# A change to a kernel

A Trainium2 kernel in raw Bass. Each change is traced through the code before it is run; then its result is given, and at the end why.

## The inputs

From the reference program:

~~~python
kernel_name = 'mk_gnn_preln_d2_gnn_r8_844b83'
~~~

The reference program's inputs, by name, type and shape:

~~~text
x: float32 [6250, 512]
src: int32 [100000]
dst: int32 [100000]
edge_attr_8: float32 [100000, 8]
L0_gnn_W: float32 [512, 512]
L0_gnn_b: float32 [512]
L0_gnn_w_att_src: float32 [8, 64]
L0_gnn_w_att_dst: float32 [8, 64]
L1_gnn_W_self: float32 [512, 512]
L1_gnn_W_neigh: float32 [512, 512]
L1_gnn_bias: float32 [512]
L1_gnn_gamma: float32 [512]
L1_gnn_beta: float32 [512]
~~~

## The kernel

This version passes the check below. Parts that the changes do not touch are left out, as marked.

~~~python
import concourse.bass as bass
from concourse import mybir
from contextlib import ExitStack
F32 = mybir.dt.float32
F32R = mybir.dt.float32r
BF16 = mybir.dt.bfloat16
I32 = mybir.dt.int32
ALU = mybir.AluOpType
ACT = mybir.ActivationFunctionType
AX = mybir.AxisListType
N_NODES, N_EDGES, DIM, HEADS = 6250, 100000, 512, 8
HEAD_DIM = DIM // HEADS
P = 128
KC = DIM // P
NT = -(-N_NODES // P)
LAST_ROWS = N_NODES - (NT - 1) * P
CHUNKS = P // HEADS
TILES = -(-N_EDGES // (P * CHUNKS)) * CHUNKS
TPC = TILES // CHUNKS
CHUNK = TPC * P
PAIRS = TILES // 2
LAST_PAIR = (N_EDGES - 1) // (2 * P)
ROWS = TILES // 8
ROW_EDGES = 8 * P
FULL_ROWS = N_EDGES // ROW_EDGES
REST = N_EDGES - FULL_ROWS * ROW_EDGES
FULL_TILES = N_EDGES // P
BUCKETS = NT + 1
PAD_DST = 8000
BIG = 1e38
EPS = 1e-5
SLOPE = 0.2
RING = 8
WEIGHED, WORK = 5, 3
AHEAD = 2
GW = 2 * DIM
EW = HEADS + 1
COUNT_STEPS, PLACE_STEPS = 8, 17
CODE = 512
def wait(eng, sem, value):
    if not (isinstance(value, int) and value <= 0):
        eng.wait_ge(sem, value)
def ring(buf, u, depth, width):
    return buf[:, bass.ds((u % depth) * width, width)]
def gnn_kernel(nc, x, src, dst, dist, w0t, b0, att_src, att_dst, wst, wnt, bias, gamma, beta, out):
    h_tab = nc.dram_tensor("h_tab", (NT * P, DIM), F32).ap()
    es_tab = nc.dram_tensor("es_tab", (NT * P, HEADS), F32).ap()
    x1_tab = nc.dram_tensor("x1_tab", (NT * P, DIM), F32).ap()
    h1_tab = nc.dram_tensor("h1_tab", (NT * P, DIM), F32).ap()
    dst_tab = nc.dram_tensor("dst_tab", (TILES * P, 1), I32).ap()
    src_tab = nc.dram_tensor("src_tab", (TILES * P, 1), I32).ap()
    dist_tab = nc.dram_tensor("dist_tab", (TILES * P, HEADS), F32).ap()
    ctx = ExitStack()
    with ctx:
        def sb(name, shape, dt=F32):
            return ctx.enter_context(nc.sbuf_tensor(name, shape, dt))
        def sem(name):
            return ctx.enter_context(nc.semaphore(name))
# ... lines 59 to 61 left out
        iota_f = sb("iota_f", [P, P])
        first_i = sb("first_i", [P, NT + 1], I32)
        first_f = sb("first_f", [P, NT + 1])
# ... lines 65 to 73 left out
        dst_e = sb("dst_e", [P, TILES])
# ... lines 75 to 80 left out
        hn = [sb(f"hn{k}", [P, DIM]) for k in range(2)]
# ... lines 82 to 92 left out
        rdeg = sb("rdeg", [P, NT])
# ... lines 94 to 97 left out
        bnd_f = sb("bnd_f", [1, 64])
        code_f = sb("code_f", [1, 64])
        code = sb("code", [1, 64], I32)
        iod = [sb(f"iod{k}", [P, P]) for k in range(2)]
        oh_b = sb("oh_b", [P, 2 * P], BF16)
        ohT_b = sb("ohT_b", [P, 2 * P], BF16)
        red = sb("red", [P, 2 * HEADS])
        oh_first = [sb(f"oh_first{t}", [P, P]) for t in range(2)]
        oh_rest = [sb(f"oh_rest{t}", [P, P]) for t in range(2)]
        ohr_first = [sb(f"ohr_first{t}", [P, P], F32R) for t in range(2)]
        ohr_rest = [sb(f"ohr_rest{t}", [P, P], F32R) for t in range(2)]
# ... lines 109 to 118 left out
        r9 = [sb(f"r9{k}", [P, EW]) for k in range(2)]
        rr = [sb(f"rr{k}", [P, EW]) for k in range(2)]
        with nc.sbuf_tensor("edf", [P, 2 * CHUNK], F32) as edf:
            pass
        with nc.sbuf_tensor("msg", [P, WEIGHED * GW], F32) as msg:
# ... lines 124 to 129 left out
        ps = [ctx.enter_context(nc.psum_tensor(f"bank{b}", [P, 512], F32)) for b in range(8)]
# ... lines 131 to 163 left out
        st_in = [sem(f"st_in{k}") for k in range(2)]
        eg_in = [sem(f"eg_in{k}") for k in range(2)]
        es_mv = [sem(f"es_mv{k}") for k in range(2)]
        d_iod = sem("d_iod"); d_oh = sem("d_oh"); d_tr = sem("d_tr"); d_cp = sem("d_cp"); d_mm = sem("d_mm")
        d_red = sem("d_red"); d_add = sem("d_add"); d_zero = sem("d_zero")
        t_tr = sem("t_tr"); t_cp = sem("t_cp"); t_x = sem("t_x"); t_v = sem("t_v"); t_pe = sem("t_pe")
        t_bt = sem("t_bt"); t_z = sem("t_z"); t_e = sem("t_e"); t_ex = sem("t_ex"); t_co = sem("t_co")
        g_in = [sem(f"g_in{k}") for k in range(RING)]
        in0 = sem("in0"); idx0 = sem("idx0"); msg0 = sem("msg0"); iod0 = sem("iod0")
        hot_f0 = sem("hot_f0"); hot_a0 = sem("hot_a0"); hot_b0 = sem("hot_b0")
        done_f0 = sem("done_f0"); done_a0 = sem("done_a0"); done_b0 = sem("done_b0")
        xl = [sem(f"xl{k}") for k in range(2)]
        x1_out = [sem(f"x1_out{k}") for k in range(2)]
        h1_out = [sem(f"h1_out{k}") for k in range(2)]
        f_r9 = sem("f_r9"); f_rr = sem("f_rr"); f_w = sem("f_w"); f_x1 = sem("f_x1"); f_st = sem("f_st")
        f_mv = sem("f_mv"); f_sd = sem("f_sd"); f_rs = sem("f_rs"); f_nm = sem("f_nm"); f_h1 = sem("f_h1")
        in1 = sem("in1"); idx1 = sem("idx1"); hi1 = sem("hi1"); lo1 = sem("lo1"); iod1 = sem("iod1")
        hot_f1 = sem("hot_f1"); hot_a1 = sem("hot_a1"); hot_b1 = sem("hot_b1")
        done_f1 = sem("done_f1"); done_a1 = sem("done_a1"); done_b1 = sem("done_b1")
        hl = [sem(f"hl{k}") for k in range(2)]
# ... lines 184 to 196 left out
        def part_of_coef(first, n):
            return coef[:, first:first + n]
# ... lines 199 to 211 left out
        def disorder(eng):
            eng.wait_ge(o_flag, 1)
            c = eng.value_load(flag[0:1, 0:1], min_val=0, max_val=N_EDGES)
            return eng.snap(c)
        def sort_tiles(eng, body):
            body(0, P)
            with eng.Fori(1, FULL_TILES) as t:
                body(t, P)
            body(FULL_TILES, N_EDGES - FULL_TILES * P)
        def bounds(eng, d):
            c = eng.value_load(code[0:1, bass.ds(d, 1)], min_val=0, max_val=LAST_PAIR * CODE + LAST_PAIR)
            lo = nc.s_assert_within(c // CODE, 0, LAST_PAIR, skip_runtime_bounds_check_because="a count of pairs")
            hi = nc.s_assert_within(c % CODE, 0, LAST_PAIR, skip_runtime_bounds_check_because="a count of pairs")
            return eng.snap(lo), eng.snap(hi)
        def rest_of(eng, lo, hi, body):
            with eng.If(lo < hi):
                with eng.Fori(lo + 1, hi + 1) as u:
                    body(u)
                eng.nop()
            eng.nop()
        def second_then_rest(eng, lo, hi, second, between, body, after=None, last=None):
            second_pair = nc.s_assert_within(lo + 1, 1, LAST_PAIR, skip_runtime_bounds_check_because="lo < hi")
            with eng.If(lo < hi):
                second(second_pair)
                eng.nop()
            between()
            with eng.If(lo < hi):
                if after:
                    after(second_pair)
                with eng.If(lo + 1 < hi):
                    with eng.Fori(lo + 2, hi + 1) as u:
                        body(u)
                    eng.nop()
                if last:
                    last(hi)
                eng.nop()
            eng.nop()
        def node_tiles(eng, body, peeled=2):
            for d in range(peeled):
                body(d, d % 2)
            with eng.Fori(peeled // 2, NT // 2 - 1) as j:
                body(2 * j, 0)
                body(2 * j + 1, 1)
            for d in range(NT - 3, NT):
                body(d, d % 2)
        def tiles_by_two(eng, body):
            body(0, 0, 0)
            body(1, 1, 0)
            with eng.Fori(1, NT // 2) as j:
                body(2 * j, 0, j)
                body(2 * j + 1, 1, j)
            body(NT - 1, 0, NT // 2)
        def from_tile(d, first):
            return not isinstance(d, int) or d >= first
        def in_tiles(d):
            return not isinstance(d, int) or 0 <= d < NT
        def tile_done(eng, d, lo, done_f, done_b):
            eng.wait_ge(done_f, d)
            eng.wait_ge(done_b, lo + WORK)
        def slot_free(eng, firsts, u, done_f, done_b):
            wait(eng, done_f, firsts)
            wait(eng, done_b, u)
        @block.sync
        def _(sp):
            def edge_rows(part, of, width, signal, skip=0):
                n, rest = FULL_ROWS * ROW_EDGES * width, REST * width - skip
                sp.dma_start(part[0:FULL_ROWS, :],
                             of[skip:n + skip].rearrange("(r e) -> r e", r=FULL_ROWS)).then_inc(signal, 16)
                sp.dma_start(part[FULL_ROWS:FULL_ROWS + 1, 0:rest],
                             of[n + skip:n + skip + rest].rearrange("(r e) -> r e", r=1)).then_inc(signal, 16)
            sp.wait_ge(padded, 5)
            edge_rows(dst_c, dst, 1, o_in)
# ... lines 284 to 288 left out
            def edge_loads(dst, src, dist):
                edge_rows(src_c, src, 1, s_ec)
                edge_rows(dist_c, dist.rearrange("e h -> (e h)"), HEADS, s_dist)
                for row, of in ((row_b0, b0), (row_as, att_src), (row_ad, att_dst)):
                    load_row(row, of, s_row)
                for c in range(CHUNKS):
                    n = min(CHUNK, N_EDGES - c * CHUNK)
                    sp.dma_start(dst_s[c * HEADS:(c + 1) * HEADS, 0:n],
                                 dst[c * CHUNK:c * CHUNK + n].rearrange("(a n) -> a n", a=1)
                                 .to_broadcast([HEADS, n])).then_inc(s_ds, 16)
            def load_row(row, of, signal):
                sp.dma_start(row[:, :], of.rearrange("(a n) -> a n", a=1).to_broadcast([P, DIM])).then_inc(signal, 16)
            def column(of, t, n):
                return of[bass.ds(t * P, n)].rearrange("(p a) -> p a", a=1)
            def feed_count(t, n):
                sp.wait_ge(c_v[0], COUNT_STEPS * t + 1)
                sp.dma_start(dst_col[0:n, :], column(dst, t, n)).then_inc(c_in[0], 16)
            def feed_place(t, n):
                for q in range(3):
                    wait(sp, c_o[q], 16 * t)
                sp.wait_ge(c_v[1], PLACE_STEPS * t + 1)
                sp.dma_start(dst_col[0:n, :], column(dst, t, n)).then_inc(c_in[1], 16)
                sp.dma_start(src_col[0:n, :], column(src, t, n)).then_inc(c_src, 16)
                sp.dma_start(dist_col[0:n, :], dist[bass.ds(t * P, n), :]).then_inc(c_dist, 16)
# ... lines 313 to 327 left out
            def store(i, k):
                sp.wait_ge(a_h, i + 1)
                sp.dma_start(h_tab[bass.ds(i * P, P), :], ho[k][:, :]).then_inc(h_out[k], 16)
                sp.wait_ge(a_es, i + 1)
                sp.dma_start(es_tab[bass.ds(i * P, P), :], es_st[k][:, :]).then_inc(es_out[k], 16)
            def load(i, k, n=P):
                sp.wait_ge(a_h0, i - 1)
                sp.dma_start(xt[k][0:n, :], x[bass.ds(i * P, n), :]).then_inc(x_in[k], 16)
# ... lines 336 to 345 left out
            def hand(j, k):
                sp.dma_start(st_i[k][:, :], src_g[:, bass.ds(j * CHUNKS, CHUNKS)]).then_inc(st_in[k], 16)
            def move(j, k, n):
                sp.wait_ge(eg_in[k], 16 * CHUNKS * (n + 1))
                sp.dma_start(es_all[:, bass.ds(j * P, P)], es_r[k][:, :]).then_inc(es_mv[k], 16)
# ... lines 351 to 392 left out
            def place(t, n):
                pool.wait_ge(c_v[1], PLACE_STEPS * (t + 1))
                pool.wait_ge(c_src, 16 * (t + 1))
                pool.wait_ge(c_dist, 16 * (t + 1))
                pool.sem_inc(p_go, 1)
                for q, (tab, col) in enumerate(((dst_tab, dst_col), (src_tab, src_col), (dist_tab, dist_col))):
                    pool.indirect_dma_start(tab, bass.IndirectOffsetOnAxis(ap=place_i, axis=0), col,
                                            None).then_inc(c_o[q], 16)
# ... lines 401 to 404 left out
            def products(i, k, n):
                pool.wait_ge(a_h, i + 1)
                wait(pool, a_es, i - 1)
                pool.tensor_tensor(ms[k][:, :], ho[k][:, :], row_as[:, :], ALU.mult).then_inc(a_ms, 1)
                wait(pool, a_ed, i - 1)
                pool.tensor_tensor(md[k][:, :], ho[k][:, :], row_ad[:, :], ALU.mult).then_inc(a_md, 1)
# ... lines 411 to 413 left out
            def group(k, n):
                pool.wait_ge(st_in[k], 16 * (n + 1))
                wait(pool, es_mv[k], 16 * n)
                pool.sem_inc(p_go, 1)
                for c in range(CHUNKS):
                    pool.indirect_dma_start(
                        es_r[k][:, c * HEADS:(c + 1) * HEADS], None, es_tab,
                        bass.IndirectOffsetOnAxis(ap=st_i[k][:, c:c + 1], axis=0)).then_inc(eg_in[k], 16)
# ... lines 422 to 428 left out
                def pair(i, m):
                    u, k = RING * i + m, m % RING
                    pool.wait_ge(idx_ready, u + 1)
                    wait(pool, used, u + 1 - RING)
                    pool.sem_inc(p_go, 1)
                    for t in range(2):
                        pool.indirect_dma_start(
                            g_ring[:, k * GW + t * DIM:k * GW + (t + 1) * DIM], None, table,
                            bass.IndirectOffsetOnAxis(ap=idx_ring[:, 2 * m + t:2 * m + t + 1], axis=0)
                        ).then_inc(landed[k], 16)
# ... lines 439 to 450 left out
        def _(act):
            def normalise(i, k, n):
                act.wait_ge(a_mv, i + 1)
                act.activation(sd[k][:, :], mv[k][:, 1:2], ACT.Sqrt, bias=eps_c[:, :]).then_inc(a_sd, 1)
                act.wait_ge(a_nm, i + 1)
                wait(act, a_tr, i - 1)
                act.activation(hn[k][:, :], xt[k][:, :], ACT.Relu, bias=nm[k][:, :],
                               scale=rs[k][:, :]).then_inc(a_h0, 1)
                act.wait_ge(a_tr, i + 1)
                wait(act, a_mm, i - 1)
                act.copy(hT[k][:, :], ps[k][:, :]).then_inc(a_hT, 1)
            act.wait_ge(k_cf, 1)
            tiles_by_two(act, normalise)
            def step_d(d, u):
                s = d + u
                act.wait_ge(d_tr, s + 2)
                act.wait_ge(d_mm, s + 1)
                act.copy(ohT_b[:, :], ps[2][:, 0:P].bitcast(BF16)).then_inc(d_cp, 1)
            def tile_d(d, k):
                lo, hi = bounds(act, d)
                step_d(d, lo)
                rest_of(act, lo, hi, lambda u: step_d(d, u))
# ... lines 473 to 480 left out
            act.activation(ex3[:, :, 0:HEADS], ex3[:, :, 0:HEADS], ACT.Exp).then_inc(t_ex, 1)
            def stage(u, ready):
                act.copy(idx_ring[:, bass.ds((u % RING) * 2, 2)], src_e[:, bass.ds(2 * u, 2)]).then_inc(ready, 1)
            for u in range(RING):
                stage(u, idx0)
            for k in range(2):
                act.dma_start(xt[k][:, :], x[k * P:(k + 1) * P, :]).then_inc(xl[k], 16)
            def new_pair0(u):
                act.wait_ge(in0, u + 1)
                stage(u + RING, idx0)
            def normalise0(d, k):
                act.wait_ge(f_rr, d + 1)
                wait(act, x1_out[k], 8 * (d - k))
                for h in range(HEADS):
                    cols = slice(h * HEAD_DIM, (h + 1) * HEAD_DIM)
                    last = act.activation(hn[k][:, cols], ps[k][:, cols], ACT.Copy, scale=rr[k][:, h:h + 1])
                last.then_inc(f_w, 1)
            def flush0(d, k):
                act.wait_ge(f_mv, d + 1)
                act.activation(sd[k][:, :], mv[k][:, 1:2], ACT.Sqrt, bias=eps_c[:, :]).then_inc(f_sd, 1)
                act.wait_ge(f_nm, d + 1)
                wait(act, h1_out[k], 8 * (d - k))
                act.activation(ho[k][:, :], hn[k][:, :], ACT.Relu, bias=nm[k][:, :],
                               scale=rs[k][:, :]).then_inc(f_h1, 1)
                act.dma_start(x1_tab[bass.ds(d * P, P), :], hn[k][:, :]).then_inc(x1_out[k], 16)
                act.wait_ge(f_h1, d + 1)
                act.dma_start(h1_tab[bass.ds(d * P, P), :], ho[k][:, :]).then_inc(h1_out[k], 16)
            def tile0(d, k):
                lo, hi = bounds(act, d)
                if from_tile(d, 2):
                    flush0(d - 2, k)
                    n = LAST_ROWS if isinstance(d, int) and d == NT - 1 else P
                    act.dma_start(xt[k][0:n, :], x[bass.ds(d * P, n), :]).then_inc(xl[k], 16)
                if from_tile(d, 1):
                    normalise0(d - 1, 1 - k)
                rest_of(act, lo, hi, lambda u: new_pair0(u + 1))
            new_pair0(0)
            new_pair0(1)
            node_tiles(act, tile0, 4)
            flush0(NT - 2, 1)
            normalise0(NT - 1, 0)
            flush0(NT - 1, 0)
            act.wait_ge(in0, PAIRS)
            for u in range(RING):
                stage(u, idx1)
            for k in range(2):
                act.wait_ge(x1_out[k], 16 * ((NT + 1 - k) // 2))
            for k in range(2):
                act.wait_ge(h1_out[k], 16 * ((NT + 1 - k) // 2))
            def load_tile(d, k):
                act.dma_start(ho[k][:, :], h1_tab[bass.ds(d * P, P), :]).then_inc(hl[k], 16)
            def load_x1(d, k):
                act.dma_start(xt[k][:, :], x1_tab[bass.ds(d * P, P), :]).then_inc(x1l[k], 16)
            def split(u):
                act.wait_ge(in1, u + 1)
                act.activation(ring(hi_r, u, WORK, GW), ring(g_ring, u, RING, GW), ACT.Copy).then_inc(hi1, 1)
                stage(u + RING, idx1)
            def new_pair1(d, u):
                slot_free(act, d + 1, u, done_f1, done_b1)
                split(u)
            def transposed1(d, k):
                act.wait_ge(m_htr, d + 1)
                wait(act, m_self, d - 1)
                act.copy(hT[k][:, :], ps[4][:, :]).then_inc(m_hT, 1)
                act.wait_ge(m_mtr, d + 1)
                wait(act, m_y, d - 1)
                act.copy(mT[k][:, :], ps[5][:, :]).then_inc(m_mT, 1)
            def mean1(d, k, lo):
                tile_done(act, d + 1, lo, done_f1, done_b1)
                wait(act, m_mtr, d - 1)
                act.activation(hn[k][:, :], ps[k][:, :], ACT.Copy, scale=rdeg[:, bass.ds(d, 1)]).then_inc(m_mn, 1)
            def sqrt1(d, k):
                act.wait_ge(n_mv, d + 1)
                act.activation(sd[k][:, :], mv[k][:, 1:2], ACT.Sqrt, bias=eps_c[:, :]).then_inc(n_sd, 1)
            def normalise1(d, k):
                act.wait_ge(n_nm, d + 1)
                wait(act, y_out[k], 8 * (d - k))
                act.activation(yo[k][:, :], ps[6 + k][:, :], ACT.Identity, bias=nm[k][:, :],
                               scale=rs[k][:, :]).then_inc(n_yn, 1)
            def store1(d, k, n=P):
                act.wait_ge(n_o, d + 1)
                act.dma_start(out[bass.ds(d * P, n), :], yo[k][0:n, :]).then_inc(y_out[k], 16)
            def load_h1(d, k):
                act.dma_start(ho[k][:, :], h1_tab[bass.ds(d * P, P), :]).then_inc(hl[k], 16)
            def load_x1(d, k):
                act.dma_start(xt[k][:, :], x1_tab[bass.ds(d * P, P), :]).then_inc(x1l[k], 16)
            def between1(d, k, lo):
                if in_tiles(d - 4):
                    normalise1(d - 4, k)
                if in_tiles(d - 2):
                    transposed1(d - 2, k)
                    if in_tiles(d):
                        load_h1(d, k)
                if in_tiles(d - 5):
                    store1(d - 5, 1 - k)
                if in_tiles(d - 3):
                    load_x1(d - 3, 1 - k)
                    sqrt1(d - 3, 1 - k)
                if in_tiles(d - 1):
                    mean1(d - 1, 1 - k, lo)
            def tile1(d, k):
                lo, hi = bounds(act, d)
                between1(d, k, lo)
                rest_of(act, lo, hi, lambda u: new_pair1(d, u + 1))
# ... lines 585 to 596 left out
        def _(pe):
# ... lines 598 to 601 left out
            def count(t, n):
                pe.wait_ge(c_v[0], COUNT_STEPS * t + 7)
                mm(ps[0][:, 0:BUCKETS], lo_hot, hi_hot, start=True, stop=True).then_inc(c_pe[0], 1)
            def look_up(t, n):
                pe.wait_ge(c_v[1], PLACE_STEPS * t + 8)
                mm(ps[0][:, 0:BUCKETS], lo_hot, hi_hot, start=True, stop=True)
                mm(ps[3][:, 0:P], ones_m, diag, start=True, stop=True)
                pe.transpose(ps[1][:, 0:P], lo_hot, ident[:, :]).then_inc(c_pe[1], 1)
                pe.wait_ge(c_v[1], PLACE_STEPS * t + 9)
                mm(ps[2][:, 0:BUCKETS], lo_hotT, table, start=True, stop=True).then_inc(c_pe[1], 1)
# ... lines 612 to 629 left out
            def project(i, k, n):
                pe.wait_ge(a_h0, i + 1)
                wait(pe, a_hT, i - 1)
                for c in range(KC):
                    last = pe.transpose(ps[k][:, c * P:(c + 1) * P], hn[k][:, c * P:(c + 1) * P], ident[:, :])
                last.then_inc(a_tr, 1)
                pe.wait_ge(a_hT, i + 1)
                wait(pe, a_hb, i - 1)
                for c in range(KC):
                    last = mm(ps[2 + k][:, :], hT[k][:, c * P:(c + 1) * P], w0[:, c * DIM:(c + 1) * DIM],
                              start=(c == 0), stop=(c == KC - 1))
                last.then_inc(a_mm, 1)
# ... lines 642 to 658 left out
            def step_d(d, u):
                s = d + u
                pe.wait_ge(d_oh, s + 1)
                pe.wait_ge(d_cp, s + 1)
                for i in range(2):
                    last = pe.transpose(ps[2][:, i * P // 2:(i + 1) * P // 2].bitcast(BF16),
                                        oh_b[:, i * P:(i + 1) * P], ident_b[:, :])
                last.then_inc(d_tr, 1)
                pe.wait_ge(d_cp, s + 2)
                pe.wait_ge(d_red, s + 1)
                for i in range(2):
                    last = mm(ps[3][:, i * 3 * HEADS:(i + 1) * 3 * HEADS], ohT_b[:, i * P:(i + 1) * P],
                              ed3[:, bass.ds(d * 3 * HEADS, 3 * HEADS)], start=True, stop=True)
                last.then_inc(d_mm, 1)
            def tile_d(d, k):
                lo, hi = bounds(pe, d)
                step_d(d, lo)
                rest_of(pe, lo, hi, lambda u: step_d(d, u))
# ... lines 677 to 701 left out
                last.then_inc(t_bt, 1)
            pe.sem_inc(done_a0, 1)
            pe.sem_inc(done_b0, WORK)
            pe.wait_ge(t_co, 2)
            def add0(k, one_hot, u, t, start):
                mm(ps[k][:, :], one_hot[:, :], msg[:, bass.ds((u % WEIGHED) * GW + t * DIM, DIM)],
                   start=start, stop=True, skip_group_check=True)
                return mm(ps[2 + k][:, 0:EW], one_hot[:, :], ex_buf[:, bass.ds((2 * u + t) * EW, EW)],
                          start=start, stop=True, skip_group_check=True)
            def first0(d, u, k):
                pe.wait_ge(msg0, u + 1)
                pe.wait_ge(hot_f0, d + 1)
                add0(k, oh_first[0], u, 0, True)
                add0(k, oh_first[1], u, 1, False).then_inc(done_f0, 1)
            def step0(u, k):
                pe.wait_ge(msg0, u + 1)
                pe.wait_ge(hot_a0, u)
                add0(k, oh_rest[0], u, 0, False).then_inc(done_a0, 1)
                pe.wait_ge(hot_b0, u)
                add0(k, oh_rest[1], u, 1, False).then_inc(done_b0, 1)
            def tile0(d, k):
                lo, hi = bounds(pe, d)
                wait(pe, f_w, d - 1)
                first0(d, lo, k)
                rest_of(pe, lo, hi, lambda u: step0(u, k))
# ... lines 727 to 730 left out
            pe.wait_ge(s_w1, 80)
            def add1(k, one_hot, u, t, start):
                for part in (hi_r, lo_r):
                    last = mm(ps[k][:, :], one_hot[:, :], part[:, bass.ds((u % WORK) * GW + t * DIM, DIM)],
                              start=start and part is hi_r, stop=True, skip_group_check=True)
                return last
            def first1(d, u, k):
                pe.wait_ge(lo1, u + 1)
                pe.wait_ge(hot_f1, d + 1)
                add1(k, ohr_first[0], u, 0, True)
                add1(k, ohr_first[1], u, 1, False).then_inc(done_f1, 1)
            def step1(u, k):
                pe.wait_ge(lo1, u + 1)
                pe.wait_ge(hot_a1, u)
                add1(k, ohr_rest[0], u, 0, False).then_inc(done_a1, 1)
                pe.wait_ge(hot_b1, u)
                add1(k, ohr_rest[1], u, 1, False).then_inc(done_b1, 1)
            def transpose1(d, k):
                pe.wait_ge(hl[k], 8 * (d - k) + 16)
                wait(pe, m_hT, d)
                for c in range(KC):
                    last = pe.transpose(ps[4][:, c * P:(c + 1) * P], ho[k][:, c * P:(c + 1) * P], ident[:, :])
                last.then_inc(m_htr, 1)
                pe.wait_ge(m_mn, d + 1)
                wait(pe, m_mT, d)
                for c in range(KC):
                    last = pe.transpose(ps[5][:, c * P:(c + 1) * P], hn[k][:, c * P:(c + 1) * P], ident[:, :])
                last.then_inc(m_mtr, 1)
            def own1(d, k):
                pe.wait_ge(m_hT, d + 1)
                wait(pe, n_yn, d - 1)
                mm(ps[6 + k][:, :], ones_r, row_bias[0:1, :], start=True, stop=False)
                for c in range(KC):
                    last = mm(ps[6 + k][:, :], hT[k][:, c * P:(c + 1) * P], ws[:, c * DIM:(c + 1) * DIM],
                              start=False, stop=False)
                last.then_inc(m_self, 1)
            def neighbours1(d, k):
                pe.wait_ge(m_mT, d + 1)
                for c in range(KC):
                    last = mm(ps[6 + k][:, :], mT[k][:, c * P:(c + 1) * P], wn[:, c * DIM:(c + 1) * DIM],
                              start=False, stop=(c == KC - 1))
                last.then_inc(m_y, 1)
            def tile1(d, k):
                lo, hi = bounds(pe, d)
                wait(pe, m_mn, d - 1)
                first1(d, lo, k)
                if in_tiles(d - 2):
                    own1(d - 2, k)
                def between():
                    if in_tiles(d - 2):
                        neighbours1(d - 2, k)
                    if in_tiles(d - 1):
                        transpose1(d - 1, 1 - k)
                second_then_rest(pe, lo, hi, lambda u: step1(u, k), between, lambda u: step1(u, k))
# ... lines 785 to 791 left out
        def _(dve):
# ... lines 793 to 813 left out
                def step(ins):
                    done[0] += 1
                    ins.then_inc(c_v[q], 1)
                    dve.wait_ge(c_v[q], per_tile * t + done[0])
# ... lines 818 to 831 left out
            def count(t, n):
                step = one_hots(0, t, n, COUNT_STEPS)
                dve.wait_ge(c_pe[0], t + 1)
                step(tt(table, table, ps[0][:, 0:BUCKETS], ALU.add))
# ... lines 836 to 883 left out
            def stats(src_t, k, s_st, s_mv, d):
                dve.bn_stats(st[k][:, :], src_t).then_inc(s_st, 1)
                dve.wait_ge(s_st, d + 1)
                dve.sem_inc(v_go, 1)
                dve.bn_aggr(mv[k][:, :], st[k][:, :]).then_inc(s_mv, 1)
            def scale_and_shift(k, s_mv, s_sd, s_rs, s_nm, d):
                dve.wait_ge(s_sd, d + 1)
                dve.reciprocal(rs[k][:, :], sd[k][:, :]).then_inc(s_rs, 1)
                dve.wait_ge(s_rs, d + 1)
                stt(nm[k][:, :], mv[k][:, 0:1], -1.0, rs[k][:, :], ALU.mult, ALU.mult).then_inc(s_nm, 1)
            def norm_stats(i, k, n):
                dve.wait_ge(x_in[k], 16 * (n + 1))
                stats(xt[k][:, :], k, a_st, a_mv, i)
                wait(dve, a_h0, i - 1)
                scale_and_shift(k, a_mv, a_sd, a_rs, a_nm, i)
            def head_terms(i, k, n):
                dve.wait_ge(a_mm, i + 1)
                wait(dve, h_out[k], 16 * n)
                wait(dve, a_md, i - 1)
                tt(ho[k][:, :], ps[2 + k][:, :], row_b0[:, :], ALU.add).then_inc(a_hb, 1)
                dve.wait_ge(a_hb, i + 1)
                stt(ho[k][:, :], ho[k][:, :], SLOPE, ho[k][:, :], ALU.mult, ALU.max).then_inc(a_h, 1)
            def head_sums(i, k, n):
                dve.wait_ge(a_ms, i + 1)
                wait(dve, es_out[k], 16 * n)
                dve.tensor_reduce(es_st[k][:, :], ms[k][:, :].rearrange("p (h e) -> p h e", h=HEADS), AX.X,
                                  ALU.add).then_inc(a_es, 1)
                dve.wait_ge(a_md, i + 1)
                dve.tensor_reduce(ed_n[:, bass.ds(i * HEADS, HEADS)],
                                  md[k][:, :].rearrange("p (h e) -> p h e", h=HEADS), AX.X, ALU.add).then_inc(a_ed, 1)
# ... lines 914 to 940 left out
            dve.wait_ge(b_row, 1)
            stt(code_f[:, 0:63], bnd_f[:, 0:63], float(CODE), bnd_f[:, 1:64], ALU.mult, ALU.add).then_inc(b_row, 1)
            dve.wait_ge(b_row, 2)
            copy(code[:, 0:63], code_f[:, 0:63]).then_inc(b_code, 1)
# ... lines 945 to 957 left out
            dve.wait_ge(s_ds, 16 * CHUNKS)
            tt(same[:, 1:CHUNK], dst_s[:, 1:CHUNK], dst_s[:, 0:CHUNK - 1], ALU.is_equal).then_inc(e_same, 1)
            copy(ends[:, 2:3], dst_s[:, 0:1])
            copy(ends[:, 3:4], dst_s[:, CHUNK - 1:CHUNK]).then_inc(e_same, 1)
            dve.wait_ge(e_same, 1)
            ts(same[:, 1:CHUNK], same[:, 1:CHUNK], 2 * BIG, -BIG, ALU.mult, ALU.add).then_inc(e_same, 1)
            dve.memset(same[:, 0:1], BIG)
            dve.memset(same[:, CHUNK:CHUNK + 1], BIG)
            dve.wait_ge(e_tr, 20)
            dve.memset(ed_e, 0.0).then_inc(d_zero, 1)
            dve.memset(ex3[:, :, HEADS:EW], 1.0)
            dve.memset(coef[:, TILES * HEADS:], 0.0)
            def new_iod(d, k, signal):
                ts(iod[k][:, :], iota_f[:, :], first_f[:, bass.ds(d, 1)], None, ALU.add).then_inc(signal, 1)
            def hot_d(d, u, k):
                dve.wait_ge(d_tr, d + u + 1)
                ts(oh_b[:, 0:P], iod[k][:, :], dst_e[:, bass.ds(2 * u, 1)], None, ALU.is_equal)
                ts(oh_b[:, P:2 * P], iod[k][:, :], dst_e[:, bass.ds(2 * u + 1, 1)], None, ALU.is_equal).then_inc(d_oh, 1)
            def add_d(s, u):
                dve.wait_ge(d_mm, s + 2)
                wait(dve, d_add, s)
                dve.tensor_reduce(red[:, :].rearrange("p (i h) -> p i h", i=2),
                                  ps[3][:, 0:6 * HEADS].rearrange("p (i q h) -> p i h q", i=2, q=3), AX.X,
                                  ALU.add).then_inc(d_red, 1)
                dve.wait_ge(d_red, s + 2)
                o = ed_e[:, bass.ds(2 * u * HEADS, 2 * HEADS)]
                tt(o, o, red[:, :], ALU.add).then_inc(d_add, 1)
            def tile_d(d, k):
                lo, hi = bounds(dve, d)
                new_iod(d, k, d_iod)
                dve.wait_ge(d_iod, d + 1)
                hot_d(d, lo, k)
                if not isinstance(d, int) or d >= 1:
                    add_d(d + lo - 1, lo)
                def body(u):
                    hot_d(d, u, k)
                    add_d(d + u - 1, u - 1)
                rest_of(dve, lo, hi, body)
            dve.sem_inc(d_red, 1)
# ... lines 997 to 1000 left out
            for k in range(2):
                dve.wait_ge(es_mv[k], 16 * ((TPC + 1 - k) // 2))
            dve.wait_ge(d_add, NT + LAST_PAIR)
            by_group = "p (c j h) -> p j c h"
            tt(ex3[:, :, 0:HEADS].rearrange("p (c j) h -> p j c h", j=TPC),
               es_all.rearrange("p (j c h) -> p j c h", c=CHUNKS, h=HEADS),
               ed_e.rearrange(by_group, c=CHUNKS, h=HEADS), ALU.add).then_inc(t_x, 1)
            dve.wait_ge(t_cp, -(-TPC // 4))
            dve.wait_ge(e_same, 3)
            v = [0]
            def link(ins):
                v[0] += 1
                ins.then_inc(t_v, 1)
                dve.wait_ge(t_v, v[0])
            def forward(initial):
                return dve.tensor_tensor_scan(fwd, same[:, 0:CHUNK], scan[:, :], initial, ALU.min, ALU.max)
            def backward(o, initial):
                return dve.tensor_tensor_scan(o[:, ::-1], same[:, CHUNK:0:-1], fwd[:, ::-1], initial, ALU.min, ALU.max)
# ... lines 1019 to 1054 left out
            for g in range(0, TPC, 4):
# ... lines 1056 to 1058 left out
                tt(mx_e.rearrange(by_group, c=CHUNKS, h=HEADS)[:, sel],
                   ps[g // 4 % 2][:, 0:m * P].rearrange("p (j c h) -> p j c h", c=CHUNKS, h=HEADS),
                   ed_e.rearrange(by_group, c=CHUNKS, h=HEADS)[:, sel], ALU.add).then_inc(t_z, 1)
            dve.wait_ge(t_z, n_g4)
            link(stt(mx_e, mx_e, SLOPE, mx_e, ALU.mult, ALU.max))
# ... lines 1064 to 1067 left out
            c8 = coef[:, 0:TILES * HEADS].rearrange("p (t h) -> p t h", h=HEADS)
            dve.wait_ge(e_ev, 20)
            tt(c8, c8, e8, ALU.mult).then_inc(t_co, 1)
            dve.memset(iod[0][0:1, 0:1], 0.0).then_inc(t_co, 1)
            dve.wait_ge(t_co, 2)
            def weigh(u):
                dve.wait_ge(in0, u + 1)
                tt(ring(msg, u, WEIGHED, GW).rearrange("p (a e) -> p a e", e=HEAD_DIM),
                   ring(g_ring, u, RING, GW).rearrange("p (a e) -> p a e", e=HEAD_DIM),
                   coef[:, bass.ds(2 * u * HEADS, 2 * HEADS)].unsqueeze(2).to_broadcast([P, 2 * HEADS, HEAD_DIM]),
                   ALU.mult).then_inc(msg0, 1)
            def one_hot(buf, k, u, t):
                return ts(buf[:, :], iod[k][:, :], dst_e[:, bass.ds(2 * u + t, 1)], None, ALU.is_equal)
            def hot_first(d, u, k, bufs, ready, done, numbers):
                wait(dve, done, d)
                dve.wait_ge(numbers, d + 1)
                one_hot(bufs[0], k, u, 0)
                one_hot(bufs[1], k, u, 1).then_inc(ready, 1)
            def hot_rest(u, k, bufs, ready_a, ready_b, done_a, done_b):
                dve.wait_ge(done_a, u)
                one_hot(bufs[0], k, u, 0).then_inc(ready_a, 1)
                dve.wait_ge(done_b, u - 1 + WORK)
                one_hot(bufs[1], k, u, 1).then_inc(ready_b, 1)
            def divisors0(d, k, lo):
                tile_done(dve, d + 1, lo, done_f0, done_b0)
                ts(r9[k][:, 0:HEADS], ps[2 + k][:, 0:HEADS], 0.5, None, ALU.max)
                ts(r9[k][:, HEADS:EW], ps[2 + k][:, HEADS:EW], 1.0, None, ALU.max).then_inc(f_r9, 1)
                dve.wait_ge(f_r9, d + 1)
                wait(dve, f_w, d - 1)
                dve.reciprocal(rr[k][:, :], r9[k][:, :]).then_inc(f_rr, 1)
                dve.wait_ge(f_rr, d + 1)
                copy(rdeg[:, bass.ds(d, 1)], rr[k][:, HEADS:EW])
            def moments0(d, k):
                dve.wait_ge(f_w, d + 1)
                dve.wait_ge(xl[k], 8 * (d - k) + 16)
                tt(hn[k][:, :], hn[k][:, :], xt[k][:, :], ALU.add).then_inc(f_x1, 1)
                dve.wait_ge(f_x1, d + 1)
                stats(hn[k][:, :], k, f_st, f_mv, d)
            def shift0(d, k):
                wait(dve, f_h1, d - 1)
                scale_and_shift(k, f_mv, f_sd, f_rs, f_nm, d)
            def tile0(d, k):
                lo, hi = bounds(dve, d)
                def hots(u):
                    hot_rest(u, k, oh_rest, hot_a0, hot_b0, done_a0, done_b0)
                def between():
                    if from_tile(d, 1):
                        divisors0(d - 1, 1 - k, lo)
                    if from_tile(d, 2):
                        moments0(d - 2, k)
                        shift0(d - 2, k)
                    if in_tiles(d + 1):
                        new_iod(d + 1, 1 - k, iod0)
                        hot_first(d + 1, hi, 1 - k, oh_first, hot_f0, done_f0, iod0)
                def body(u):
                    hots(u)
                    weigh(u + AHEAD - 1)
                second_then_rest(dve, lo, hi, hots, between, body, last=lambda u: weigh(u + AHEAD))
            for u in range(AHEAD + 1):
                weigh(u)
            new_iod(0, 0, iod0)
            hot_first(0, 0, 0, oh_first, hot_f0, done_f0, iod0)
            node_tiles(dve, tile0, 4)
            moments0(NT - 2, 1)
            divisors0(NT - 1, 0, LAST_PAIR)
            shift0(NT - 2, 1)
            moments0(NT - 1, 0)
            shift0(NT - 1, 0)
            def new_pair1(u):
                dve.wait_ge(hi1, u + 1)
                tt(ring(lo_r, u, WORK, GW), ring(g_ring, u, RING, GW), ring(hi_r, u, WORK, GW).bitcast(F32),
                   ALU.subtract).then_inc(lo1, 1)
            def moments1(d, k):
                dve.wait_ge(m_y, d + 1)
                stats(ps[6 + k][:, :], k, n_st, n_mv, d)
            def final1(d, k):
                dve.wait_ge(n_yn, d + 1)
                tt(yo[k][:, :], yo[k][:, :], row_gamma[:, :], ALU.mult).then_inc(n_g, 1)
                dve.wait_ge(n_g, d + 1)
                tt(yo[k][:, :], yo[k][:, :], row_beta[:, :], ALU.add).then_inc(n_b, 1)
                dve.wait_ge(n_b, d + 1)
                dve.wait_ge(x1l[k], 8 * (d - k) + 16)
                tt(yo[k][:, :], yo[k][:, :], xt[k][:, :], ALU.add).then_inc(n_o, 1)
            def between1(d, k):
                if in_tiles(d - 3):
                    moments1(d - 3, 1 - k)
                if in_tiles(d - 4):
                    final1(d - 4, k)
                if in_tiles(d - 3):
                    scale_and_shift(1 - k, n_mv, n_sd, n_rs, n_nm, d - 3)
            def tile1(d, k):
                lo, hi = bounds(dve, d)
                def hots(u):
                    hot_rest(u, k, ohr_rest, hot_a1, hot_b1, done_a1, done_b1)
                def body(u):
                    hots(u)
                    new_pair1(u + 1)
                def between():
                    between1(d, k)
                    if in_tiles(d + 1):
                        if from_tile(d, 1):
                            tile_done(dve, d, lo, done_f1, done_b1)
                        new_iod(d + 1, 1 - k, iod1)
                        hot_first(d + 1, hi, 1 - k, ohr_first, hot_f1, done_f1, iod1)
                second_then_rest(dve, lo, hi, hots, between, body, after=lambda u: new_pair1(u + 1))
            dve.memset(ones_r, 1.0).then_inc(m_one, 1)
            for u in range(2):
                new_pair1(u)
            new_iod(0, 0, iod1)
            hot_first(0, 0, 0, ohr_first, hot_f1, done_f1, iod1)
            node_tiles(dve, tile1, 6)
            for d in range(NT, NT + 4):
                between1(d, d % 2)
def kernel(x, src, dst, edge_attr_8, L0_gnn_W, L0_gnn_b, L0_gnn_w_att_src, L0_gnn_w_att_dst,
# ... lines 1182 to 1194 left out
    args = [nc.dram_tensor(k, a.shape, mybir.dt.from_np(a.dtype), kind="ExternalInput").ap()
            for k, a in arrays.items()]
    out = nc.dram_tensor("out", (N_NODES, DIM), F32, kind="ExternalOutput").ap()
# ... lines 1198 to 1200 left out
~~~

## The check

Each version is built for the chip and then run in the instruction-level simulator with its race detector on. The run must end, and the outputs must be finite and agree with the reference within bounds. A version can fail by a data race, a semaphore race, a deadlock, NaN or inf, wrong values, a read of memory that it has not written, or a refusal by the build. The simulator fills memory that was never written with NaN and refuses most reads of bytes that still belong to an earlier tile.

## Change 1, to the kernel above

~~~diff
--- before.py
+++ after.py
@@ -98,7 +98,6 @@
         bnd_f = sb("bnd_f", [1, 64])
         code_f = sb("code_f", [1, 64])
         code = sb("code", [1, 64], I32)
-        iod = [sb(f"iod{k}", [P, P]) for k in range(2)]
         oh_b = sb("oh_b", [P, 2 * P], BF16)
         ohT_b = sb("ohT_b", [P, 2 * P], BF16)
         red = sb("red", [P, 2 * HEADS])
@@ -164,12 +163,12 @@
         st_in = [sem(f"st_in{k}") for k in range(2)]
         eg_in = [sem(f"eg_in{k}") for k in range(2)]
         es_mv = [sem(f"es_mv{k}") for k in range(2)]
-        d_iod = sem("d_iod"); d_oh = sem("d_oh"); d_tr = sem("d_tr"); d_cp = sem("d_cp"); d_mm = sem("d_mm")
+        d_oh = sem("d_oh"); d_tr = sem("d_tr"); d_cp = sem("d_cp"); d_mm = sem("d_mm")
         d_red = sem("d_red"); d_add = sem("d_add"); d_zero = sem("d_zero")
         t_tr = sem("t_tr"); t_cp = sem("t_cp"); t_x = sem("t_x"); t_v = sem("t_v"); t_pe = sem("t_pe")
         t_bt = sem("t_bt"); t_z = sem("t_z"); t_e = sem("t_e"); t_ex = sem("t_ex"); t_co = sem("t_co")
         g_in = [sem(f"g_in{k}") for k in range(RING)]
-        in0 = sem("in0"); idx0 = sem("idx0"); msg0 = sem("msg0"); iod0 = sem("iod0")
+        in0 = sem("in0"); idx0 = sem("idx0"); msg0 = sem("msg0")
         hot_f0 = sem("hot_f0"); hot_a0 = sem("hot_a0"); hot_b0 = sem("hot_b0")
         done_f0 = sem("done_f0"); done_a0 = sem("done_a0"); done_b0 = sem("done_b0")
         xl = [sem(f"xl{k}") for k in range(2)]
@@ -177,7 +176,7 @@
         h1_out = [sem(f"h1_out{k}") for k in range(2)]
         f_r9 = sem("f_r9"); f_rr = sem("f_rr"); f_w = sem("f_w"); f_x1 = sem("f_x1"); f_st = sem("f_st")
         f_mv = sem("f_mv"); f_sd = sem("f_sd"); f_rs = sem("f_rs"); f_nm = sem("f_nm"); f_h1 = sem("f_h1")
-        in1 = sem("in1"); idx1 = sem("idx1"); hi1 = sem("hi1"); lo1 = sem("lo1"); iod1 = sem("iod1")
+        in1 = sem("in1"); idx1 = sem("idx1"); hi1 = sem("hi1"); lo1 = sem("lo1")
         hot_f1 = sem("hot_f1"); hot_a1 = sem("hot_a1"); hot_b1 = sem("hot_b1")
         done_f1 = sem("done_f1"); done_a1 = sem("done_a1"); done_b1 = sem("done_b1")
         hl = [sem(f"hl{k}") for k in range(2)]
@@ -229,23 +228,26 @@
                     body(u)
                 eng.nop()
             eng.nop()
-        def second_then_rest(eng, lo, hi, second, between, body, after=None, last=None):
+        def second_then_rest(eng, lo, hi, second, between, body, after=None, end=None, last=None):
             second_pair = nc.s_assert_within(lo + 1, 1, LAST_PAIR, skip_runtime_bounds_check_because="lo < hi")
-            with eng.If(lo < hi):
-                second(second_pair)
+            def if_second(step):
+                with eng.If(lo < hi):
+                    step()
+                    eng.nop()
                 eng.nop()
+            if_second(lambda: second(second_pair))
             between()
-            with eng.If(lo < hi):
-                if after:
-                    after(second_pair)
-                with eng.If(lo + 1 < hi):
-                    with eng.Fori(lo + 2, hi + 1) as u:
-                        body(u)
-                    eng.nop()
-                if last:
-                    last(hi)
+            if after:
+                if_second(lambda: after(second_pair))
+            with eng.If(lo + 1 < hi):
+                with eng.Fori(lo + 2, hi + 1) as u:
+                    body(u)
                 eng.nop()
             eng.nop()
+            if end:
+                end()
+            if last:
+                if_second(lambda: last(hi))
         def node_tiles(eng, body, peeled=2):
             for d in range(peeled):
                 body(d, d % 2)
@@ -491,6 +493,7 @@
             def normalise0(d, k):
                 act.wait_ge(f_rr, d + 1)
                 wait(act, x1_out[k], 8 * (d - k))
+                act.copy(rdeg[:, bass.ds(d, 1)], rr[k][:, HEADS:EW])
                 for h in range(HEADS):
                     cols = slice(h * HEAD_DIM, (h + 1) * HEAD_DIM)
                     last = act.activation(hn[k][:, cols], ps[k][:, cols], ACT.Copy, scale=rr[k][:, h:h + 1])
@@ -702,7 +705,7 @@
                 last.then_inc(t_bt, 1)
             pe.sem_inc(done_a0, 1)
             pe.sem_inc(done_b0, WORK)
-            pe.wait_ge(t_co, 2)
+            pe.wait_ge(t_co, 1)
             def add0(k, one_hot, u, t, start):
                 mm(ps[k][:, :], one_hot[:, :], msg[:, bass.ds((u % WEIGHED) * GW + t * DIM, DIM)],
                    start=start, stop=True, skip_group_check=True)
@@ -967,12 +970,13 @@
             dve.memset(ed_e, 0.0).then_inc(d_zero, 1)
             dve.memset(ex3[:, :, HEADS:EW], 1.0)
             dve.memset(coef[:, TILES * HEADS:], 0.0)
-            def new_iod(d, k, signal):
-                ts(iod[k][:, :], iota_f[:, :], first_f[:, bass.ds(d, 1)], None, ALU.add).then_inc(signal, 1)
-            def hot_d(d, u, k):
+            def one_hot(o, d, u, t):
+                return ts(o, iota_f[:, :], first_f[:, bass.ds(d, 1)], dst_e[:, bass.ds(2 * u + t, 1)],
+                          ALU.add, ALU.is_equal)
+            def hot_d(d, u):
                 dve.wait_ge(d_tr, d + u + 1)
-                ts(oh_b[:, 0:P], iod[k][:, :], dst_e[:, bass.ds(2 * u, 1)], None, ALU.is_equal)
-                ts(oh_b[:, P:2 * P], iod[k][:, :], dst_e[:, bass.ds(2 * u + 1, 1)], None, ALU.is_equal).then_inc(d_oh, 1)
+                one_hot(oh_b[:, 0:P], d, u, 0)
+                one_hot(oh_b[:, P:2 * P], d, u, 1).then_inc(d_oh, 1)
             def add_d(s, u):
                 dve.wait_ge(d_mm, s + 2)
                 wait(dve, d_add, s)
@@ -984,13 +988,11 @@
                 tt(o, o, red[:, :], ALU.add).then_inc(d_add, 1)
             def tile_d(d, k):
                 lo, hi = bounds(dve, d)
-                new_iod(d, k, d_iod)
-                dve.wait_ge(d_iod, d + 1)
-                hot_d(d, lo, k)
+                hot_d(d, lo)
                 if not isinstance(d, int) or d >= 1:
                     add_d(d + lo - 1, lo)
                 def body(u):
-                    hot_d(d, u, k)
+                    hot_d(d, u)
                     add_d(d + u - 1, u - 1)
                 rest_of(dve, lo, hi, body)
             dve.sem_inc(d_red, 1)
@@ -1068,35 +1070,28 @@
             c8 = coef[:, 0:TILES * HEADS].rearrange("p (t h) -> p t h", h=HEADS)
             dve.wait_ge(e_ev, 20)
             tt(c8, c8, e8, ALU.mult).then_inc(t_co, 1)
-            dve.memset(iod[0][0:1, 0:1], 0.0).then_inc(t_co, 1)
-            dve.wait_ge(t_co, 2)
+            dve.wait_ge(t_co, 1)
             def weigh(u):
                 dve.wait_ge(in0, u + 1)
                 tt(ring(msg, u, WEIGHED, GW).rearrange("p (a e) -> p a e", e=HEAD_DIM),
                    ring(g_ring, u, RING, GW).rearrange("p (a e) -> p a e", e=HEAD_DIM),
                    coef[:, bass.ds(2 * u * HEADS, 2 * HEADS)].unsqueeze(2).to_broadcast([P, 2 * HEADS, HEAD_DIM]),
                    ALU.mult).then_inc(msg0, 1)
-            def one_hot(buf, k, u, t):
-                return ts(buf[:, :], iod[k][:, :], dst_e[:, bass.ds(2 * u + t, 1)], None, ALU.is_equal)
-            def hot_first(d, u, k, bufs, ready, done, numbers):
+            def hot_first(d, u, bufs, ready, done):
                 wait(dve, done, d)
-                dve.wait_ge(numbers, d + 1)
-                one_hot(bufs[0], k, u, 0)
-                one_hot(bufs[1], k, u, 1).then_inc(ready, 1)
-            def hot_rest(u, k, bufs, ready_a, ready_b, done_a, done_b):
+                one_hot(bufs[0][:, :], d, u, 0)
+                one_hot(bufs[1][:, :], d, u, 1).then_inc(ready, 1)
+            def hot_rest(d, u, bufs, ready_a, ready_b, done_a, done_b):
                 dve.wait_ge(done_a, u)
-                one_hot(bufs[0], k, u, 0).then_inc(ready_a, 1)
+                one_hot(bufs[0][:, :], d, u, 0).then_inc(ready_a, 1)
                 dve.wait_ge(done_b, u - 1 + WORK)
-                one_hot(bufs[1], k, u, 1).then_inc(ready_b, 1)
+                one_hot(bufs[1][:, :], d, u, 1).then_inc(ready_b, 1)
             def divisors0(d, k, lo):
                 tile_done(dve, d + 1, lo, done_f0, done_b0)
-                ts(r9[k][:, 0:HEADS], ps[2 + k][:, 0:HEADS], 0.5, None, ALU.max)
-                ts(r9[k][:, HEADS:EW], ps[2 + k][:, HEADS:EW], 1.0, None, ALU.max).then_inc(f_r9, 1)
+                ts(r9[k][:, :], ps[2 + k][:, 0:EW], 0.5, None, ALU.max).then_inc(f_r9, 1)
                 dve.wait_ge(f_r9, d + 1)
                 wait(dve, f_w, d - 1)
                 dve.reciprocal(rr[k][:, :], r9[k][:, :]).then_inc(f_rr, 1)
-                dve.wait_ge(f_rr, d + 1)
-                copy(rdeg[:, bass.ds(d, 1)], rr[k][:, HEADS:EW])
             def moments0(d, k):
                 dve.wait_ge(f_w, d + 1)
                 dve.wait_ge(xl[k], 8 * (d - k) + 16)
@@ -1109,24 +1104,24 @@
             def tile0(d, k):
                 lo, hi = bounds(dve, d)
                 def hots(u):
-                    hot_rest(u, k, oh_rest, hot_a0, hot_b0, done_a0, done_b0)
+                    hot_rest(d, u, oh_rest, hot_a0, hot_b0, done_a0, done_b0)
                 def between():
                     if from_tile(d, 1):
                         divisors0(d - 1, 1 - k, lo)
                     if from_tile(d, 2):
                         moments0(d - 2, k)
+                def end():
+                    if in_tiles(d + 1):
+                        hot_first(d + 1, hi, oh_first, hot_f0, done_f0)
+                    if from_tile(d, 2):
                         shift0(d - 2, k)
-                    if in_tiles(d + 1):
-                        new_iod(d + 1, 1 - k, iod0)
-                        hot_first(d + 1, hi, 1 - k, oh_first, hot_f0, done_f0, iod0)
                 def body(u):
                     hots(u)
                     weigh(u + AHEAD - 1)
-                second_then_rest(dve, lo, hi, hots, between, body, last=lambda u: weigh(u + AHEAD))
+                second_then_rest(dve, lo, hi, hots, between, body, end=end, last=lambda u: weigh(u + AHEAD))
             for u in range(AHEAD + 1):
                 weigh(u)
-            new_iod(0, 0, iod0)
-            hot_first(0, 0, 0, oh_first, hot_f0, done_f0, iod0)
+            hot_first(0, 0, oh_first, hot_f0, done_f0)
             node_tiles(dve, tile0, 4)
             moments0(NT - 2, 1)
             divisors0(NT - 1, 0, LAST_PAIR)
@@ -1158,23 +1153,19 @@
             def tile1(d, k):
                 lo, hi = bounds(dve, d)
                 def hots(u):
-                    hot_rest(u, k, ohr_rest, hot_a1, hot_b1, done_a1, done_b1)
+                    hot_rest(d, u, ohr_rest, hot_a1, hot_b1, done_a1, done_b1)
                 def body(u):
                     hots(u)
                     new_pair1(u + 1)
                 def between():
                     between1(d, k)
                     if in_tiles(d + 1):
-                        if from_tile(d, 1):
-                            tile_done(dve, d, lo, done_f1, done_b1)
-                        new_iod(d + 1, 1 - k, iod1)
-                        hot_first(d + 1, hi, 1 - k, ohr_first, hot_f1, done_f1, iod1)
+                        hot_first(d + 1, hi, ohr_first, hot_f1, done_f1)
                 second_then_rest(dve, lo, hi, hots, between, body, after=lambda u: new_pair1(u + 1))
             dve.memset(ones_r, 1.0).then_inc(m_one, 1)
             for u in range(2):
                 new_pair1(u)
-            new_iod(0, 0, iod1)
-            hot_first(0, 0, 0, ohr_first, hot_f1, done_f1, iod1)
+            hot_first(0, 0, ohr_first, hot_f1, done_f1)
             node_tiles(dve, tile1, 6)
             for d in range(NT, NT + 4):
                 between1(d, d % 2)
~~~

### Trace

1. The hunks in order.
 - `iod` (two [P, P] SBUF buffers) goes, with `d_iod`, `iod0` and `iod1`.
 - `second_then_rest` gets flat `If` blocks and a new hook `end`, run after the `Fori` and before `last`.
 - ACT `normalise0` gains `act.copy(rdeg[:, d], rr[k][:, HEADS:EW])`.
 - PE and DVE wait `t_co` for 1 instead of 2, and the memset of `iod` goes.
 - `one_hot` becomes one `ts` on `iota_f` with two pointer scalars, `first_f` and `dst_e`. It feeds `oh_b`, `oh_first`, `oh_rest` and the `ohr_*` buffers.
 - `divisors0` uses one floor, 0.5, and loses the wait on `f_rr` and the copy to `rdeg`.
 - In DVE `tile0`, `shift0(d - 2)` and `hot_first(d + 1)` move from `between` to `end`.
 - In DVE `tile1`, `tile_done` and `new_iod` go.

2. Is the two-scalar `ts` legal? `first_f` and `dst_e` come from `sb(...)` with default F32, so both scalars share a dtype, which the Trainium skill's page on DVE scalar operands requires. The order `ALU.add, ALU.is_equal` computes (iota + first) == dst, the old value on small integers. `first_f` was already read by `new_iod` and `dst_e` by the old `one_hot`, so both have writers before these points. The old read-after-write through `iod` is gone along with its waits.

3. Are the one-hot buffers overwritten too early? `hot_first(d+1)` waits `done_f0` for d+1, which `first0(d)` supplies with its last matmul. `hot_rest(u)` waits `done_a0 >= u`, that is, step0(u-1), since `done_a0` starts at 1. `oh_b` keeps its wait on `d_tr`. In phase 1 the removed `tile_done` guarded the reuse of `iod`; `hot_first` still waits `done_f1 >= d+1`, and `mean1` has its own `tile_done`. These close.

4. `t_co`: `tt(c8, c8, e8, ...)` increments it once, and both visible waits ask for 1. This closes on the printed lines.

5. `r9` and `rdeg`: column HEADS of the PSUM sum is an edge count (`ex3[:, :, HEADS:EW]` is 1.0). For a count of 1 or more the floor 0.5 changes nothing. For 0, `rdeg` becomes 2 instead of 1, but `mean1` multiplies a zero sum, so the result is 0 either way. In `normalise0` the copy follows `act.wait_ge(f_rr, d + 1)`, so `rr` has been written. The next reciprocal into the same `rr[k]` waits for `f_w` of tile d-2, and `f_w` is incremented by an activation issued after the copy on ACT's strict FIFO queue. Is `rdeg` visible when `mean1` reads it on ACT? `f_w` goes to DVE `moments0`, whose `f_mv` is waited on by `flush0` on ACT; that orders the copy before phase 1.

6. Flattened `If` blocks: with lo = hi nothing runs except `between` and `end`; with hi = lo+1, second, after and last run; with more, the loop runs u = lo+2..hi. The trips match the old ones.

7. Moving `shift0`: who waits for it? It increments `f_nm`. ACT `tile0(d)` begins with `flush0(d - 2, k)`, which executes `act.wait_ge(f_nm, d + 1)` on its own argument, so `f_nm >= d-1`. Only after that does ACT reach `rest_of(act, lo, hi, lambda u: new_pair0(u + 1))`. So during the whole DVE loop of tile d, ACT stages no more indices. Does the DVE loop need them?

8. What is staged when ACT stops. `new_pair0(v)` stages pair v+8. Before tile 0, pairs 0..7 are staged, then `new_pair0(0)` and `(1)` add 8 and 9. Tile d-1 ends with `new_pair0(hi+1)` for its hi. `code` packs `bnd[d]` and `bnd[d+1]`, so hi of tile d-1 is lo of tile d. At `flush0(d-2)` in tile d, ACT has therefore staged up to pair lo+1+8 = lo+9. POOL's `pair` waits `idx_ready >= u+1`, so pairs through lo+9 can be gathered and `in0` can reach lo+10. The lines around `pair` that increment `in0` are partly left out, but a pair cannot be gathered ahead of its index.

9. What DVE needs in the loop. `body(u)` calls `weigh(u + AHEAD - 1)` = `weigh(u+1)`, which waits `in0 >= u+2`.
 - First trip, u = lo+2: `in0 >= lo+4`, met.
 - Middle trip, u = lo+5: `in0 >= lo+7`, met.
 - Last trip, u = hi: `in0 >= hi+2`, met only if hi+2 <= lo+10, so hi-lo <= 8.

 With hi-lo = 9 the last trip calls `weigh(lo+10)` and needs `in0 >= lo+11`. Pair lo+10 is staged by `new_pair0(lo+2)`, which is in ACT's `rest_of` of tile d, behind the `f_nm` wait. That increment is in DVE's `end`, behind the loop. The cycle closes: DVE waits for `in0`, POOL for `idx0`, ACT for `f_nm`, and DVE owes `f_nm`. In the old order `shift0` ran in `between`, so ACT was released before the loop.

10. Does hi-lo reach 9? The mean is 100000/6250 = 16 edges per node, so a 128-node tile holds 2048 edges, exactly 8 pairs of 256. The input generator is not printed. With randomly drawn destinations the count per tile spreads by about 45 edges, and a tile spans 9 pair boundaries whenever the running offset drifts upward over a multiple of 256. To avoid 9 everywhere, the 48 full tiles, which sum to about 384 pairs, must be nearly all exactly 8. That needs the drift never to cross a multiple of 256 upward, which is unlikely since it starts on such a multiple. Only a perfectly regular graph, or a lucky draw, would escape. A skewed graph would exceed 8 sooner.

11. Could another place break the cycle or fail sooner? Tiles 0 and 1 have no `flush0`, so the stall needs d >= 2, which leaves 47 tiles. PE is not the blocker: `first0(d)` got its `hot_f0` in `end` of tile d-1, and `step0` follows `hots`. `weigh(hi+2)` in `last` runs after `end`, so ACT is already free by then. The `msg` ring is safe: `weigh(u+1)` reuses the slot of pair u-4, and `hot_rest(u)` has waited for step0(u-1). The tail, `moments0(NT-2)`, `divisors0(NT-1)`, `shift0(NT-2)`, matches ACT's `flush0(NT-2)`, `normalise0(NT-1)`.

12. Weighing: steps 2 to 6 and 11 show no race, wrong value or illegal operand. The fault is the move of `shift0` behind a loop that needs more than ACT's 8-pair lead plus 2. It is certain on every schedule once a tile with d >= 2 has hi-lo >= 9, and that is very likely with these counts. The forecast is a hang in phase 0, with DVE stopped at `dve.wait_ge(in0, u + 1)` and ACT at `act.wait_ge(f_nm, d + 1)`. The remaining doubt is the unseen degree distribution.

Verdict before the run: it deadlocks (chance of passing: 12 in 100).

### Result

The version deadlocked.

~~~text
DeadlockException: Deadlock detected!
simulate(): machine quiescent with 6 timeline(s) still parked — deadlock:
  Core 0: SP waits for PL, PL waits for ACT, ACT waits for DVE, DVE waits for SP.
  The program has branches, so an instruction said to be still to come may never run.
  Core 0: SP is stuck at I-342 (EventSemaphore): g_in1 (Sem168) is 352 and must be >= 384. PL I-876 (DMACopy, kernel.py:437) adds 16 on each pass of its loop, and PL is stuck in that loop at I-871; 5 more instructions would add to it.
  Core 0: PL is stuck at I-871 (RegisterAlu, just before kernel.py:437): idx0 (Sem176) is 89 and must be >= 90. ACT I-1719 (TensorCopy, kernel.py:485) would add 1, but comes 20 instructions after I-1688, where ACT is stuck; 6 more instructions would add to it.
  Core 0: ACT is stuck at I-1688 (Activation, kernel.py:506): f_nm (Sem198) is 0 and must be >= 1. DVE I-8188 (TensorScalarPtr, kernel.py:896) would add 1, but comes 12 instructions after I-11752, where DVE is stuck; 8 more instructions would add to it.
  Core 0: DVE is stuck at I-11752 (FusedRegOps, just before kernel.py:1076): in0 (Sem175) is 89 and must be >= 90. SP I-340 (EventSemaphore) adds 1 on each pass of its loop, and SP is stuck in that loop at I-342; 8 more instructions would add to it.
  Core 0: PE is stuck at I-4425 (EventSemaphore, just before kernel.py:710): msg0 (Sem177) is 89 and must be >= 90. DVE I-8135 (TensorTensor, kernel.py:1076) adds 1 on each pass of its loop, and DVE is stuck in that loop at I-11752; 13 more instructions would add to it.
~~~

## Trying a fix

Steps 7 to 9 found it. In tile 2, `flush0` stops ACT at `f_nm` 0 of 1; `idx0` is 89, so lo is 79. DVE's `weigh(89)` needs `in0` 90 before `end` reaches `shift0`. Moving `shift0` into `between` frees ACT before the loop.

~~~diff
--- before.py
+++ after.py
@@ -1111,9 +1111,8 @@
                     if from_tile(d, 2):
                         moments0(d - 2, k)
+                        shift0(d - 2, k)
                 def end():
                     if in_tiles(d + 1):
                         hot_first(d + 1, hi, oh_first, hot_f0, done_f0)
-                    if from_tile(d, 2):
-                        shift0(d - 2, k)
                 def body(u):
                     hots(u)
~~~

ACT now gets `f_nm` before DVE enters the loop, so it can continue staging pairs. `shift0` waits only for ACT's `f_sd` and `f_h1`, as in the passing version. `hot_first` may stay in `end`, since only PE's next tile needs it. No buffer or semaphore is added. The remaining risk is a fault hidden until now in the two-scalar one-hots, the `rdeg` copy or phase 1; their printed orderings close. Chance of passing: 88 in 100.

The patched version passed the check.

The run confirms that the patched version completes within the bounds; it was not run on a chip. The patch cures the fault and takes back only the late `shift0`: DVE again waits for `f_sd` ahead of its loop. "`shift0` waits only for ACT's `f_sd` and `f_h1`" is false, since `scale_and_shift` also has `dve.wait_ge(s_rs, d + 1)`. Another place to mend might be ACT: the `f_nm` wait and what follows it in `flush0(d - 2, k)` could be put off to the next tile, but no further than `normalise0(d, k)`, which waits for that store of `hn[k]` before it overwrites the buffer.

## Why change 1 failed

The rule is in the code: a wait ahead of work that feeds a loop must not need a signal that comes behind that loop, if the loop can use up what is already staged. Before the change `shift0` stood in `between`, ahead of DVE's `Fori`, so ACT could go on to `new_pair0` while the loop ran. The cycle is in the semaphore program itself, so a chip would hang too (not run).

The trace in hindsight. The forecast was right, and steps 7 to 9 decided it. Step 10 leaned on a guess about unprinted inputs. Its random-graph case did not apply: two tiles reaching pair 79, against a mean of 8 pairs per tile, is the skewed graph it named last. The doubt whether a tile from tile 2 on reaches 9 is settled by DVE's wait for `in0` 90 inside the loop of tile 2: `weigh(89)` belongs to the trip u = 88, so hi - lo is at least 9 there. Step 8 rested partly on left-out `in0` lines; SP's stall on `g_in1` and its increment of `in0` bear it out. The patched version passed with the rest of the change in place, which agrees with the weighing in step 12.

To carry over. When a producer's step is moved behind its own loop, list who waits for it, and check whether that waiter must first feed the loop; then compare the prefetched lead with the longest trip count.
